# A change to a kernel

A Trainium2 kernel in raw Bass. Each change is traced through the code before it is run; then its result is given, and at the end why.

## The inputs

From the reference program:

~~~python
kernel_name = 'mk_recurrent_d1_jaxref_r8_3ba47d'
~~~

The reference program's inputs, by name, type and shape:

~~~text
L0_attn_hidden_states: float32 [1, 1024, 512]
L0_attn_in_proj_w: float32 [18560, 512]
L0_attn_conv_w: float32 [10240, 1, 4]
L0_attn_conv_b: float32 [10240]
L0_attn_dt_bias: float32 [128]
L0_attn_A_log: float32 [128]
L0_attn_D: float32 [128]
L0_attn_norm_w: float32 [8192]
L0_attn_out_proj_w: float32 [512, 8192]
L0_ffn_W: float32 [512, 512]
L0_ffn_b: float32 [512]
L0_ffn_A: float32 [4, 8, 512]
L0_ffn_Bm: float32 [4, 512, 8]
L0_ffn_Wr: float32 [4, 512]
~~~

## The kernel

This version passes the check below. Parts that the changes do not touch are left out, as marked.

~~~python
import concourse.bass as bass
from concourse import mybir
from contextlib import ExitStack
F32, F32R, BF16 = mybir.dt.float32, mybir.dt.float32r, mybir.dt.bfloat16
ALU, ACT, AX = mybir.AluOpType, mybir.ActivationFunctionType, mybir.AxisListType
P = 128
L, DIM, H, HD, G = 1024, 512, 128, 64, 8
C = L // P
KD = DIM // P
HH = 8
CH = HH * HD
TH = CH // P
NHG = H // HH
NX = H * HD // P
# ... lines 15 to 20 stand in the diff
UNITS = 2 * C
SEGK = 3 + 3 * HH
TMW = 4 * C * HH
PLAN = [[("x", 0)], [("g", 0)], [("x", 1)], [("g", 1)], [("x", 2)], [("g", 2)], [("x", 3)], [("g", 3)],
        [("B", 0)], [("C", 0)], [("x", 0)], [("g", 0), ("x", 1)], [("g", 1)], [("x", 2), ("g", 2)],
# ... lines 26 to 33 stand in the diff
    def __add__(self, n):
        return At(self.g, self.per, self.base + n)
    def __sub__(self, n):
        return At(self.g, self.per, self.base - n)
    def times(self, k):
        return At(self.g, self.per * k, self.base * k)
# ... lines 40 to 42 left out
    def __init__(self, kind, i, T, n, g, target, conv2, second=False):
        self.second = second
        self.conv2 = conv2
        self.kind, self.i, self.T, self.n, self.g, self.target = kind, i, T, n, g, target
        self.conv = kind != "g"
        self.slot = T.base % 2
def tiles_of_unit(g, u):
# ... lines 50 to 52 left out
    for v, row in enumerate(PLAN):
        for place, (kind, i) in enumerate(row):
            if v == u:
                T = At(g, 18, len(FIRST) + t)
# ... lines 57 to 71 left out
def build(nc, hidden, w_in, w_out, dt_par, d_vec, w_ffn, w_lr, bm_b, out):
    ctx = ExitStack()
    with ctx:
        def sb(name, shape, dt=F32):
            return ctx.enter_context(nc.sbuf_tensor(name, shape, dt))
        def sem(name):
            return ctx.enter_context(nc.semaphore(name))
# ... lines 79 to 85 stand in the diff
        w_raw = sb("w_raw", [P, 2, WROW])
        w_hi = sb("w_hi", [P, 2, KD, P], F32R)
        w_lo = sb("w_lo", [P, 2, KD, P], F32R)
        w_par = sb("w_par", [P, 2, 8])
        wo_raw = sb("wo_raw", [P, TH, DIM + 4])
        wo_hi = sb("wo_hi", [P, TH, DIM], F32R)
        wo_lo = sb("wo_lo", [P, TH, DIM], F32R)
        acc = sb("acc", [P, C, DIM])
        tm = sb("tm", [P, 2, 4, C, HH])
        d_bc = sb("d_bc", [P, 2, HH])
        b_nx = sb("b_nx", [P, C, P])
        c_nx = sb("c_nx", [P, C, P])
        g_nx = sb("g_nx", [P, C, P])
        b_cur = sb("b_cur", [P, C, P])
        c_cur = sb("c_cur", [P, C, P])
        g_cur = sb("g_cur", [P, C, P])
        raw = sb("raw", [P, L])
        cv = sb("cv", [P, L])
        xT = sb("xT", [P, L])
# ... lines 105 to 113 left out
        y_sb = sb("y_sb", [P, CH])
        junk = sb("junk", [P, CH], BF16)
        yg = sb("yg", [P, TH, P])
# ... lines 117 to 119 left out
        st_dec = sb("st_dec", [P, HH, HD])
        ident = sb("ident", [P, P])
# ... lines 122 to 124 left out
        rs = sb("rs", [P, 6, C])
# ... lines 126 to 131 left out
        pa = ctx.enter_context(nc.psum_tensor("pa", [P, 2, 512], F32))
        p_xb = ctx.enter_context(nc.psum_tensor("p_xb", [P, 4, P], F32))
        p_seg = ctx.enter_context(nc.psum_tensor("p_seg", [P, 512], F32))
        p_yd = ctx.enter_context(nc.psum_tensor("p_yd", [P, HH, HD], F32))
        p_yo = ctx.enter_context(nc.psum_tensor("p_yo", [P, HH, HD], F32))
        p_st = ctx.enter_context(nc.psum_tensor("p_st", [P, HH, HD], F32))
        p_out = ctx.enter_context(nc.psum_tensor("p_out", [P, DIM], F32))
# ... lines 139 to 143 left out
        s_proj = sem("s_proj")
        s_pa = sem("s_pa")
        s_tap0 = sem("s_tap0")
        s_taps = sem("s_taps")
        s_silu = sem("s_silu")
        s_xb = sem("s_xb")
        s_xbv = sem("s_xbv")
# ... lines 151 to 162 left out
        s_xdt = sem("s_xdt")
        s_xdec = sem("s_xdec")
        s_xd = sem("s_xd")
# ... lines 166 to 177 left out
        s_op = sem("s_op")
        s_acc = sem("s_acc")
        s_bc = sem("s_bc")
# ... lines 181 to 189 stand in the diff
        s_std = sem("s_std")
        s_xn = sem("s_xn")
        s_xnt = sem("s_xnt")
        s_xhi = sem("s_xhi")
        s_xlo = sem("s_xlo")
        s_hi0 = sem("s_hi0")
        s_lo0 = sem("s_lo0")
# ... lines 197 to 201 left out
        s_cum = sem("s_cum")
        s_e = sem("s_e")
        s_mv0 = sem("s_mv0")
        s_part = sem("s_part")
        s_diag = sem("s_diag")
        s_tmt = sem("s_tmt")
        s_tmv = sem("s_tmv")
        s_lr = sem("s_lr")
        s_lrv = sem("s_lrv")
        s_lrt = sem("s_lrt")
        s_zero = sem("s_zero")
        s_lmx = sem("s_lmx")
        s_lex = sem("s_lex")
# ... lines 215 to 229 stand in the diff
        s_sum = [sem("s_sum0"), sem("s_sum1")]
        s_out = sem("s_out")
        def ge(eng, s, n):
            if isinstance(n, At):
                n = n.value()
            if not isinstance(n, int):
                eng.wait_ge(s, n)
            elif n > 0:
                eng.wait_ge(s, n)
# ... lines 239 to 245 left out
        def is_last(g):
            return isinstance(g, int) and g == G - 1
# ... lines 248 to 259 left out
        def early_split(g, u):
            nxt = [] if is_last(g) and u + 1 >= C else tiles_of_unit(g, u + 1)
            return nxt[:1] if len(made(g, u)) < 2 else []
        def later_split(g, u):
            nxt = [] if is_last(g) and u + 1 >= C else tiles_of_unit(g, u + 1)
# ... lines 265 to 270 stand in the diff
            return At(g, 2 * C - 2, (C - 1) * (u // C) + u % C)
        def decays_state(g, u):
            return At(g, 2 * C - 4, (C - 2) * (u // C) + u % C - 1)
        tmp = x_tm[:, 0].rearrange("p c n -> p (c n)").rearrange("p (a b) -> p a b", a=4)
        staging = x_tm[:, 1].rearrange("p c n -> p (c n)").rearrange("p (g q c h) -> p g q c h", g=NHG, q=4, c=C)
        mf = m_t[:].rearrange("p b h l -> p b (h l)")
        parts = m_t[:].rearrange("p b h l -> p (b h l)").bitcast(BF16)[:, 0:3 * L].rearrange("p (k l) -> p k l", k=3)
        st_flat = st[:].rearrange("p b h d -> p (b h d)")
        w_hi1 = w_hi[:, 1].rearrange("p k n -> p (k n)")[:, 0:KD * NLR]
# ... lines 280 to 294 stand in the diff
            def fixed(n):
                return n if isinstance(n, int) else sp.snap(n)
            def all_ge(*waits):
# ... lines 298 to 327 left out
            def load_wo(g, hg):
                all_ge((s_wohi, At(g, 2 * TH, hg * TH)), (s_wolo, At(g, 2 * TH, hg * TH)))
                src = w_out[bass.ds((g * 2 + hg) * TH, TH)].rearrange("t p n -> p t n")
                sp.dma_start(wo_raw[:], src).then_inc(s_wo, 16)
            def store_gate(t):
                ge(sp, s_pa, t.T.times(2) + 2)
                dst = sg_d[bass.ds(t.g * 2 + t.target, 1), :, :, t.i:t.i + 1].rearrange("a c p t l -> p (a c t) l")
                sp.dma_start(dst, sg_out[:].rearrange("p (c l) -> p c l", c=C)).then_inc(s_sgst, 16)
            def load_gate(g, u):
                if u % C == 0:
                    ge(sp, s_sgst, At(g, 8, 4 * (u // C) + 4).times(16))
                    sp.sem_inc(s_stored, 1)
                ge(sp, s_yg, unit(g, u) - 1)
# ... lines 341 to 381 stand in the diff
            sp.wait_ge(s_segst, 16)
            sp.wait_ge(s_const, 1)
# ... lines 384 to 386 left out
            load_half_group(0, 0)
            for t in first[EARLY + 4:]:
# ... lines 389 to 396 stand in the diff
            def body(g):
                for u in range(UNITS):
                    if u > 0:
                        gates = [t for t in made(g, u - 1) if not t.conv]
                    else:
                        gates = [] if is_first(g) else tiles_of_unit(g - 1, UNITS - 1)
# ... lines 403 to 409 left out
                    if u == 2:
                        load_wo(g, 1)
                    if u == C + 1 and not is_last(g):
                        load_half_group(g + 1, 0)
                    if u == C + 2 and not is_last(g):
                        load_wo(g + 1, 0)
# ... lines 416 to 425 stand in the diff
                sp.dma_start(ov[:, c], acc[:, c]).then_inc(s_out, 16)
            sp.wait_ge(s_out, 16 * C)
        @block.gpsimd
        def _(pool):
            def split_lo(t):
                ge(pool, s_whi, t.T + 1)
                ge(pool, s_taps, t.conv2.times(3))
                pool.tensor_tensor(w_lo[:, t.slot].rearrange("p k n -> p (k n)"), w_raw[:, t.slot, 0:KD * P],
                                   w_hi[:, t.slot].rearrange("p k n -> p (k n)").bitcast(F32),
                                   ALU.subtract).then_inc(s_wlo, 1)
                pool.tensor_copy(w_par[:, t.slot], w_raw[:, t.slot, KD * P:WROW]).then_inc(s_wpar, 1)
            def x_factors(g, u):
                g, u = (g + 1, 0) if u == UNITS else (g, u)
                c, b, hb = u % C, u % 2, u // C
# ... lines 440 to 449 left out
                pool.tensor_tensor(xdt[:, b], xv, bc(0), ALU.mult).then_inc(s_xdt, 1)
# ... lines 451 to 454 left out
            def d_factor(g, u):
                g, u = (g + 1, 0) if u == UNITS else (g, u)
                c, hb = u % C, u // C
# ... lines 458 to 460 left out
                pool.tensor_tensor(xd[:], xv, d_bc[:, hb, :][:, :, None].to_broadcast([P, HH, HD]),
                                   ALU.mult).then_inc(s_xd, 1)
            def decay_state(g, u):
                c, hb = u % C, u // C
# ... lines 465 to 467 left out
            def y_lo(U):
                ge(pool, s_yhi, U + 1)
                pool.tensor_tensor(yg_lo[:], yg[:], yg_hi[:].bitcast(F32), ALU.subtract).then_inc(s_ylo, 1)
            pool.memset(ident[:], 0.0).then_inc(s_set, 1)
# ... lines 472 to 476 left out
            pool.memset(lgT[NE * NR:NE * NR + 1, :], 1.0).then_inc(s_set, 1)
            pool.wait_ge(s_set, 6)
            pool.affine_select(out=ident[:], in_=ident[:], compare_op=ALU.not_equal, fill=1.0,
                               base=0, pattern=[[-1, P]], channel_multiplier=1).then_inc(s_set, 1)
            pool.affine_select(out=mask[:], in_=mask[:], compare_op=ALU.is_ge, fill=0.0,
                               base=0, pattern=[[1, P]], channel_multiplier=-1).then_inc(s_set, 1)
            for b in range(2):
                pool.affine_select(out=seg_r[:, b], in_=seg_r[:, b], compare_op=ALU.is_ge, fill=0.0,
                                   base=-3, pattern=[[-3, HH], [0, P]], channel_multiplier=1).then_inc(s_set, 1)
                pool.wait_ge(s_set, 9 + 2 * b)
                pool.affine_select(out=seg_r[:, b], in_=seg_r[:, b], compare_op=ALU.is_ge, fill=0.0,
                                   base=5, pattern=[[3, HH], [0, P]], channel_multiplier=-1).then_inc(s_set, 1)
            pool.wait_ge(s_set, 12)
            pool.nop().then_inc(s_const, 1)
            pool.wait_ge(s_hi0, 1)
            pool.tensor_tensor(w_lo[:, 0].rearrange("p k n -> p (k n)"), w_raw[:, 0, 0:KD * P],
                               w_hi[:, 0].rearrange("p k n -> p (k n)").bitcast(F32), ALU.subtract).then_inc(s_lo0, 1)
            pool.wait_ge(s_hi0, 2)
            pool.tensor_tensor(w_lo1, w_raw[:, 1, 0:KD * NLR], w_hi1.bitcast(F32), ALU.subtract).then_inc(s_lo0, 1)
# ... lines 496 to 503 stand in the diff
            pool.wait_ge(s_cum, 1)
            for k in range(3):
# ... lines 506 to 508 left out
                if k < 2:
                    pool.tensor_tensor(st_flat, rest, parts[:, k], ALU.subtract).then_inc(s_pool, 1)
# ... lines 511 to 515 left out
            def body(g):
                for u in range(UNITS):
# ... lines 518 to 524 left out
                    if not (is_last(g) and u == UNITS - 1):
                        x_factors(g, u + 1)
                    for t in later_split(g, u):
# ... lines 528 to 539 stand in the diff
                ge(act, s_raw[t.slot], At(t.g, 9, (t.T.base // 2) + 1).times(16))
                ge(act, s_proj, (t.T - 1).times(2))
                act.activation(w_hi[:, t.slot].rearrange("p k n -> p (k n)"), w_raw[:, t.slot, 0:KD * P],
                               ACT.Copy).then_inc(s_whi, 1)
            def from_psum(t, b):
                ge(act, s_proj, t.T.times(2) + (b + 1))
                cs = slice(b * 512, b * 512 + 512)
                if t.conv:
                    if b == 0:
                        ge(act, s_taps, t.n.times(3))
                    act.activation(raw[:, cs], pa[:, b], ACT.Copy).then_inc(s_pa, 1)
                else:
                    if b == 0:
                        ge(act, s_sgst, t.n.times(16))
                    act.activation(sg_out[:, cs], pa[:, b], ACT.Silu).then_inc(s_pa, 1)
            def tap0(t):
                ge(act, s_wpar, t.T + 1)
                ge(act, s_pa, t.T.times(2) + 2)
                ge(act, s_silu, t.n)
                act.activation(cv[:], raw[:], ACT.Identity, scale=w_par[:, t.slot, 3:4],
                               bias=w_par[:, t.slot, 4:5]).then_inc(s_tap0, 1)
            def silu(t):
                if t.conv:
                    ge(act, s_taps, (t.n + 1).times(3))
                    ge(act, s_xb, t.n.times(2))
                    dst = c_nx[:].rearrange("p c l -> p (c l)") if t.kind == "C" else xT[:]
                    if t.kind == "C":
                        ge(act, s_bc, At(t.g, 3, 3 if t.target else 0))
                    act.activation(dst, cv[:], ACT.Silu).then_inc(s_silu, 1)
# ... lines 569 to 582 left out
            def y_hi(U):
                ge(act, s_yg, U + 1)
                ge(act, s_op, U)
                act.activation(yg_hi[:], yg[:], ACT.Copy).then_inc(s_yhi, 1)
            def square(g, u):
# ... lines 588 to 590 left out
                act.activation(junk[:], y_sb[:], ACT.Square, accum_out=sq[:, u:u + 1]).then_inc(s_sq, 1)
            def split_wo(g, hg):
                ge(act, s_wo, At(g, 32, 16 * hg + 16))
                ge(act, s_op, unit(g, hg * C))
                for i in range(TH):
                    act.activation(wo_hi[:, i], wo_raw[:, i, 0:DIM], ACT.Copy,
                                   scale=wo_raw[:, i, DIM:DIM + 1]).then_inc(s_wohi, 1)
            act.wait_ge(s_mv, C)
            act.activation(rs[:, 1], rs[:, 0], ACT.Sqrt).then_inc(s_std, 1)
            act.wait_ge(s_wdt, 32)
            act.activation(w_hi[:, 0].rearrange("p k n -> p (k n)"), w_raw[:, 0, 0:KD * P], ACT.Copy).then_inc(s_hi0, 1)
            act.wait_ge(s_wlr, 16)
            act.activation(w_hi1, w_raw[:, 1, 0:KD * NLR], ACT.Copy).then_inc(s_hi0, 1)
# ... lines 604 to 611 stand in the diff
            first = first_tiles()
            split_hi(first[0])
            act.wait_ge(s_abs, 1)
            act.activation(tmp[:, 3], tmp[:, 2], ACT.Exp, scale=-1.0).then_inc(s_u, 1)
            act.wait_ge(s_lr, 1)
# ... lines 617 to 629 stand in the diff
                split_hi(first[t.T.base + 2])
                if t is first[0]:
                    act.preload_act_table(ACT.Exp)
# ... lines 633 to 652 stand in the diff
                    split_hi(first[t.T.base + 2])
                else:
                    for n in tiles_of_unit(0, 0):
                        if n.T.base == t.T.base + 2:
# ... lines 657 to 669 stand in the diff
                    now = made(g, u)
                    more = not (is_last(g) and u == UNITS - 1)
# ... lines 672 to 675 left out
                    if now:
# ... lines 677 to 685 left out
                    if more:
                        seg_relu(g, u + 1, 1)
                        act.preload_act_table(ACT.Exp)
                        seg_exp(g, u + 1)
                    if now:
                        act.preload_act_table(ACT.Silu)
                    for t in later_split(g, u):
                        split_hi(t)
# ... lines 694 to 706 stand in the diff
        def _(dve):
            steps = [0]
            def link(ins):
                steps[0] += 1
                ins.then_inc(s_dve, 1)
# ... lines 712 to 718 left out
            def taps(t):
                ge(dve, s_tap0, t.n + 1)
                for j in range(1, TAPS):
                    if j > 1:
                        ge(dve, s_taps, t.n.times(3) + (j - 1))
                    dve.scalar_tensor_tensor(out=cv[:, j:L], in0=raw[:, 0:L - j],
                                             scalar=w_par[:, t.slot, 3 - j:4 - j], in1=cv[:, j:L],
                                             op0=ALU.mult, op1=ALU.add).then_inc(s_taps, 1)
            def take_xb(t, b):
                ge(dve, s_xb, t.n.times(2) + (b + 1))
                cs = slice(4 * b, 4 * b + 4)
                if t.kind == "x":
# ... lines 731 to 743 stand in the diff
                g, u = (g + 1, 0) if u == UNITS else (g, u)
                U = unit(g, u)
                for b in range(2):
                    ge(dve, s_exp, U.times(2) + (b + 1))
# ... lines 748 to 750 left out
            def combine(g, u):
                c, hb = u % C, u // C
                U = unit(g, u)
                ge(dve, s_xd, U + 1)
                if c:
# ... lines 756 to 761 left out
                    dve.tensor_tensor(t1[:], t1[:], xd[:], ALU.add).then_inc(s_t1, 1)
# ... lines 763 to 766 left out
                dve.tensor_tensor(y_sb[:].rearrange("p (h d) -> p h d", h=HH), p_yd[:], t1[:] if c else xd[:],
                                  ALU.add).then_inc(s_y, 1)
                if c < C - 1:
                    ge(dve, s_stm, leaves_state(g, u) + 1)
                    if c == 0:
                        ins = dve.tensor_copy(st[:, 1], p_st[:])
                    else:
                        ge(dve, s_sdec, decays_state(g, u) + 1)
                        ins = dve.tensor_tensor(st[:, (u + 1) % 2], p_st[:], st_dec[:], ALU.add)
                    ins.then_inc(s_st, 1)
            def add_out(c, U):
                ge(dve, s_op, U + 1)
                ge(dve, s_acc, U - (C - 1))
                dve.tensor_tensor(acc[:, c], p_out[:], acc[:, c], ALU.add).then_inc(s_acc, 1)
# ... lines 781 to 789 left out
            def split_wo(g, hg):
                for i in range(TH):
                    ge(dve, s_wohi, At(g, 2 * TH, hg * TH + i + 1))
                    dve.scalar_tensor_tensor(out=wo_lo[:, i], in0=wo_raw[:, i, 0:DIM],
                                             scalar=wo_raw[:, i, DIM:DIM + 1], in1=wo_hi[:, i].bitcast(F32),
                                             op0=ALU.mult, op1=ALU.subtract).then_inc(s_wolo, 1)
            def take_over(dst, src, read, n_read, written, n_written):
                ge(dve, read, n_read)
                ge(dve, written, n_written)
                dve.tensor_copy(dst[:], src[:]).then_inc(s_bc, 1)
# ... lines 800 to 805 left out
            dve.tensor_scalar(rs[:, 0], mv[:, :, 1], EPS, None, ALU.add).then_inc(s_mv, C)
            dve.wait_ge(s_std, 1)
            rsqrt(0)
            for c in range(C):
                dve.tensor_scalar(acc[:, c], acc[:, c], mv[:, c, 0:1], rs[:, 5, c:c + 1],
                                  ALU.subtract, ALU.mult).then_inc(s_xn, 1)
            for c in range(C):
                dve.wait_ge(s_xhi, c + 1)
                dve.tensor_tensor(xn_lo[:, :, c * P:(c + 1) * P], in_banks[c % 4],
                                  xn_hi[:, :, c * P:(c + 1) * P].bitcast(F32), ALU.subtract).then_inc(s_xlo, 1)
# ... lines 816 to 826 left out
            dve.wait_ge(s_lrt, 1)
            link(dve.tensor_copy(lr.rearrange("p c n -> p (c n)"), p_xb[:].rearrange("p a b -> p (a b)")[:, 0:C * NLR]))
            link(dve.tensor_reduce(out=lmax[:, 0], in_=lr[:, :, NE * NR:NLR], op=ALU.max, axis=AX.X))
            dve.tensor_tensor(lexp[:], lr[:, :, NE * NR:NLR], lmax[:, 0, :][:, :, None].to_broadcast([P, C, NE]),
                              ALU.subtract).then_inc(s_lmx, 1)
# ... lines 832 to 837 left out
            link(dve.tensor_tensor(lexp[:], lexp[:], lmax[:, 3, :][:, :, None].to_broadcast([P, C, NE]), ALU.mult))
            dve.tensor_tensor(lg, lr[:, :, 0:NE * NR].rearrange("p c (e r) -> p c e r", e=NE),
                              lexp[:][:, :, :, None].to_broadcast([P, C, NE, NR]), ALU.mult).then_inc(s_lg, 1)
            for n in (13, 11, 9, 7, 5, 3):
                link(dve.scalar_tensor_tensor(out=mf[:, 0], in0=mf[:, 0], scalar=1.0 / n, in1=mf[:, 1],
# ... lines 843 to 849 stand in the diff
                                          op0=ALU.mult, op1=ALU.add))
            link(dve.tensor_scalar(tmp[:, 3], tmp[:, 0], par[:, 3:4], None, ALU.mult))
            link(dve.memset(cv[:], 1.0))
            link(dve.memset(cv[:].rearrange("p (c l) -> p c l", c=C)[:, :, 0:1], 0.0))
            dve.tensor_tensor_scan(tmp[:, 1], cv[:], tmp[:, 3], 0.0, ALU.mult, ALU.add).then_inc(s_cum, 1)
            dve.wait_ge(s_cum, 1)
            cum = tmp[:, 1].rearrange("p (c l) -> p c l", c=C)
            dve.tensor_tensor(tmp[:, 3].rearrange("p (c l) -> p c l", c=C),
                              cum[:, :, P - 1:P].to_broadcast([P, C, P]), cum, ALU.subtract).then_inc(s_cum, 1)
            dve.wait_ge(s_e, 2)
            dve.tensor_tensor(tmp[:, 3].rearrange("p (c h) -> p c h", c=C),
                              ident[:][:, None, :].to_broadcast([P, C, P]),
                              tmp[:, 2].rearrange("p (c l) -> p c l", c=C)[:, :, P - 1:P].to_broadcast([P, C, P]),
                              ALU.mult).then_inc(s_diag, 1)
            for n in range(8):
                q, b = n // 2, n % 2
                dve.wait_ge(s_tmt, n + 1)
                bank = (p_st if b else p_yd)[:].rearrange("p h d -> p (h d)")
# ... lines 868 to 888 stand in the diff
            def body(g):
                for u in range(UNITS):
                    U = unit(g, u)
                    now = made(g, u)
# ... lines 893 to 905 left out
                    if u == UNITS - 1 and not is_last(g):
                        take_over(g_cur, g_nx, s_m, unit(g, UNITS).times(2), s_xbv, At(g, 20, 2 * (6 + 6)))
                        dve.wait_ge(s_bc, 3 * g + 4)
# ... lines 909 to 914 left out
                    if u == UNITS - 1 and not is_last(g):
                        take_over(b_cur, b_nx, s_stm, leaves_state(g, UNITS), s_xbv, At(g, 20, 2 * (6 + 5)))
                        take_over(c_cur, c_nx, s_yo, leaves_state(g, UNITS), s_silu, At(g, 10, 6 + 6))
                ge(dve, s_sq, unit(g, UNITS))
                dve.tensor_tensor(sq_tot[:], sq_tot[:], sq[:, 0:C], ALU.add).then_inc(s_sqh, 1)
                dve.wait_ge(s_sqh, 2 * g + 1)
                dve.tensor_tensor(sq_tot[:], sq_tot[:], sq[:, C:UNITS], ALU.add).then_inc(s_sqh, 1)
                dve.wait_ge(s_sqh, 2 * g + 2)
            groups(dve, body)
# ... lines 924 to 941 stand in the diff
                n = len(parts_)
                for i, (a, b) in enumerate(parts_):
                    ins = pe.matmul(out, a, b, start=first and i == 0, stop=last and i == n - 1)
                return ins
            def project(t, b):
                if b == 0:
                    ge(pe, s_wlo, t.T + 1)
                ge(pe, s_pa, t.T.times(2) + b - 1)
                ps = [(w[:, t.slot, k], x[:, k, b * 512:b * 512 + 512]) for k in range(KD)
                      for w, x in ((w_hi, xn_hi), (w_hi, xn_lo), (w_lo, xn_hi))]
                three(pa[:, b], ps, True, True).then_inc(s_proj, 1)
# ... lines 953 to 965 stand in the diff
                U = unit(g, u)
                if b == 0:
# ... lines 968 to 970 left out
                ge(pe, s_relu, U.times(2) + b - (1 if is_last(g) and u > C + 1 else 0))
# ... lines 972 to 976 left out
            def chunk(g, u):
# ... lines 978 to 982 left out
                for h in range(HH):
                    ins = pe.matmul(p_yd[:, h], m_t[:, b, h], xdt[:, b, h], start=True, stop=True)
                ins.then_inc(s_yd, 1)
# ... lines 986 to 997 left out
            def transpose_y(g, u):
# ... lines 999 to 1001 left out
                for i in range(TH):
                    ins = pe.transpose(p_yo[:].rearrange("p h d -> p (h d)")[:, i * P:(i + 1) * P],
                                       y_sb[:, i * P:(i + 1) * P], ident[:])
                ins.then_inc(s_yt, 1)
            def project_out(U, wo_count):
# ... lines 1007 to 1009 left out
                ps = [(y[:, i], w[:, i]) for i in range(TH)
                      for y, w in ((yg_hi, wo_hi), (yg_hi, wo_lo), (yg_lo, wo_hi))]
                three(p_out[:], ps, True, True).then_inc(s_op, 1)
            pe.wait_ge(s_const, 1)
            for c in range(C):
# ... lines 1015 to 1017 left out
                for k in range(KD):
                    ins = pe.transpose(in_banks[c % 4][:, k], acc[:, c, k * P:(k + 1) * P], ident[:])
                ins.then_inc(s_xnt, 1)
            pe.wait_ge(s_lo0, 1)
            for b in range(2):
                pe.wait_ge(s_xlo, C // 2 * (b + 1))
                ps = [(w[:, 0, k], x[:, k, b * 512:b * 512 + 512]) for k in range(KD)
                      for w, x in ((w_hi, xn_hi), (w_hi, xn_lo), (w_lo, xn_hi))]
                ins = three(pa[:, b], ps, True, True)
            ins.then_inc(s_dtp, 1)
            pe.wait_ge(s_lo0, 2)
            for b in range(2):
                ps = [(w[:, k * NLR:(k + 1) * NLR], x[:, k, b * 512:b * 512 + 512]) for k in range(KD)
# ... lines 1031 to 1045 stand in the diff
            project(first[0], 1)
            pe.wait_ge(s_lrv, 2)
            for c in range(C):
# ... lines 1049 to 1073 stand in the diff
                if q < 3:
                    src = (tmp[:, 0], tmp[:, 2], cv[:])[q]
                    for i in range(4):
                        ins = pe.transpose(bank[:, i * P:(i + 1) * P], src[:, (4 * b + i) * P:(4 * b + i + 1) * P],
                                           ident[:])
# ... lines 1079 to 1099 stand in the diff
                    more = not (is_last(g) and u == UNITS - 1)
                    now = made(g, u)
                    if now:
                        project(now[0], 0)
                    if more:
                        segment(g, u + 1, 0)
                    if now:
                        project(now[0], 1)
                    if more:
                        segment(g, u + 1, 1)
                    chunk(g, u)
# ... lines 1111 to 1116 stand in the diff
                        transpose_out(t, 1)
                    transpose_y(g, u)
                    for t in now[1:]:
# ... lines 1120 to 1125 stand in the diff
    import concourse.bacc as bacc
    from concourse import mybir as mb
    from concourse.bass_utils import run_bass_kernel_spmd as run
# ... lines 1129 to 1143 left out
    w_ffn = pre("ffn_W").reshape(DIM, KD, P).transpose(2, 1, 0)
    lr_rows = np.concatenate([pre("ffn_A").reshape(NE * NR, DIM), pre("ffn_Wr")], axis=0)
    w_lr = lr_rows.reshape(NLR, KD, P).transpose(2, 1, 0).reshape(P, KD * NLR)
    bm_b = np.concatenate([pre("ffn_Bm").transpose(0, 2, 1).reshape(NE * NR, DIM), pre("ffn_b")[None]], axis=0)
# ... lines 1148 to 1157 left out
~~~

## The check

Each version is built for the chip and then run in the instruction-level simulator with its race detector on. The run must end, and the outputs must be finite and agree with the reference within bounds. A version can fail by a data race, a semaphore race, a deadlock, NaN or inf, wrong values, a read of memory that it has not written, or a refusal by the build. The simulator fills memory that was never written with NaN and refuses most reads of bytes that still belong to an earlier tile.

## Change 1, to the kernel above

~~~diff
--- before.py
+++ after.py
@@ -15,6 +15,7 @@
 WROW = KD * P + 8
 TAPS = 4
 EPS = 1e-5
+FH = DIM // 2
 NE, NR = 4, 8
 NLR = NE * NR + NE
 LORA_SCALE = 2.0
@@ -26,8 +27,6 @@
         [("x", 3)], [("g", 3)]]
 FIRST = [("g", 0), ("g", 1), ("g", 2), ("B", 0), ("C", 0), ("x", 0), ("x", 1), ("x", 2), ("x", 3), ("g", 3)]
 EARLY = 3
-FFN_EARLY = 4
-FFN_AT = 0
 class At:
     def __init__(self, g, per, base):
         self.g, self.per, self.base = g, per, base
@@ -79,7 +78,7 @@
         seg_d = nc.dram_tensor("seg_d", [H, 3, L], BF16).ap()
         tm_d = nc.dram_tensor("tm_d", [NHG, P, TMW], F32).ap()
         sg_d = nc.dram_tensor("sg_d", [NHG, C, P, TH, P], F32).ap()
-        ffn_d = nc.dram_tensor("ffn_d", [C, P, DIM], F32).ap()
+        lg_d = nc.dram_tensor("lg_d", [NE * NR + 1, L], F32).ap()
         xn_hi = sb("xn_hi", [P, KD, L], F32R)
         xn_lo = sb("xn_lo", [P, KD, L], F32R)
         x_tm = sb("x_tm", [P, 2, C, CH])
@@ -181,9 +180,7 @@
         s_sqh = sem("s_sqh")
         s_hid = [sem(f"s_hid{i}") for i in range(4)]
         s_wdt = sem("s_wdt")
-        s_wff = sem("s_wff")
         s_wlr = sem("s_wlr")
-        s_bmb = sem("s_bmb")
         s_set = sem("s_set")
         s_const = sem("s_const")
         s_mv = sem("s_mv")
@@ -215,15 +212,17 @@
         s_lg = sem("s_lg")
         s_lgt = sem("s_lgt")
         s_lgv = sem("s_lgv")
-        s_ff = sem("s_ff")
-        s_ffs = sem("s_ffs")
-        s_ffst = [sem("s_ffst0"), sem("s_ffst1")]
+        s_lgst = sem("s_lgst")
         s_segst = sem("s_segst")
         s_tmst = sem("s_tmst")
         s_dve = sem("s_dve")
         s_pool = sem("s_pool")
-        s_res = sem("s_res")
-        s_ffld = [sem("s_ffld0"), sem("s_ffld1")]
+        s_fwld = sem("s_fwld")
+        s_fwhi = sem("s_fwhi")
+        s_fwlo = sem("s_fwlo")
+        s_ff = sem("s_ff")
+        s_ffs = sem("s_ffs")
+        s_res = [sem("s_res0"), sem("s_res1")]
         s_rms = sem("s_rms")
         s_rsd = sem("s_rsd")
         s_fin = sem("s_fin")
@@ -265,6 +264,8 @@
             return nxt[1:] if len(made(g, u)) < 2 else nxt
         def seg_bank(g, u, b):
             return pa[:, b] if is_last(g) and u > C else p_seg[:]
+        def xb_bank(t, b):
+            return p_xb[:] if t.target or b == 0 else in_banks[2]
         def with_state(g, u):
             return At(g, 2 * C - 2, (C - 1) * (u // C) + u % C - 1)
         def leaves_state(g, u):
@@ -280,15 +281,24 @@
         w_lo1 = w_lo[:, 1].rearrange("p k n -> p (k n)")[:, 0:KD * NLR]
         lgT = c_cur[:].rearrange("p c n -> p (c n)")[0:NE * NR + 1, :]
         lr_cm = raw[0:NLR, :]
-        ff_out = [yg[:].rearrange("p t l -> p (t l)"), st_dec[:].rearrange("p h d -> p (h d)")]
         in_banks = [p_xb[:], p_seg[:].rearrange("p (k l) -> p k l", k=KD),
                     p_yd[:].rearrange("p h d -> p (h d)").rearrange("p (k l) -> p k l", k=KD),
                     p_st[:].rearrange("p h d -> p (h d)").rearrange("p (k l) -> p k l", k=KD)]
+        lgt_banks = [p_seg[0:NE * NR, :], p_yd[:].rearrange("p h d -> p (h d)")[0:NE * NR, :]]
         lr_banks = [p_yd[:].rearrange("p h d -> p (h d)")[0:NLR, :], p_st[:].rearrange("p h d -> p (h d)")[0:NLR, :]]
         ones = b_cur[:, 0]
         lr = t1[:].rearrange("p h d -> p (h d)")[:, 0:C * NLR].rearrange("p (c n) -> p c n", c=C)
         lg = xd[:].rearrange("p h d -> p (h d)")[:, 0:C * NE * NR].rearrange("p (c e r) -> p c e r", c=C, e=NE)
-        bmb = y_sb[0:NE * NR + 1, :]
+        fw_hi = w_hi[:].rearrange("p s k n -> p (s k n)").rearrange("p (k n) -> p k n", k=KD)
+        fw_lo = w_lo[:].rearrange("p s k n -> p (s k n)").rearrange("p (k n) -> p k n", k=KD)
+        def fw_raw(h, q):
+            return (b_nx, c_nx)[q][:].rearrange("p c l -> p (c l)").rearrange("p (k n) -> p k n", k=2
+                                                                              )[:, :, h * FH:(h + 1) * FH]
+        lg_end = g_nx[:].rearrange("p c l -> p (c l)")[0:NE * NR + 1, :]
+        bmb = raw[0:NE * NR + 1, 0:DIM]
+        ffn_bank = p_xb[:].rearrange("p a b -> p (a b)").rearrange("p (m n) -> p m n", m=2)
+        TILES = 2 * NX + 2 * G
+        CONV = NX + 2 * G
         block = ctx.enter_context(nc.Block())
         @block.sync
         def _(sp):
@@ -341,41 +351,42 @@
                 src = sg_d[bass.ds(g * 2 + u // C, 1), u % C].rearrange("a p t l -> (a p) t l")
                 sp.dma_start(sg_in[:, u % 2], src).then_inc(s_sgld[u % 2], 16)
             hv = hidden.rearrange("a (c p) n -> p (a c) n", p=P)
-            def load_end(n):
-                ge(sp, s_xd, (G - 1) * UNITS + C + n)
-                if n == 1:
-                    for b in range(2):
-                        sp.wait_ge(s_ffst[b], 8 * C)
-                    sp.dma_start(x_tm[:, 0], hv).then_inc(s_res, 16)
-                if n > 2:
-                    sp.wait_ge(s_ffld[(n - 1) % 2], 16 * ((n - 1) // 2))
-                sp.dma_start(x_tm[:, 1, n - 1], ffn_d[n - 1]).then_inc(s_ffld[(n - 1) % 2], 16)
+            def load_ffn():
+                sp.wait_ge(s_bc, 3 * G)
+                sp.wait_ge(s_lgst, 16)
+                for t, k in ((b_nx, 0), (c_nx, 2)):
+                    sp.dma_start(t[:].rearrange("p c l -> p (c l)").rearrange("p (k n) -> p k n", k=2),
+                                 w_ffn[:, k:k + 2]).then_inc(s_fwld, 16)
+                sp.dma_start(lg_end, lg_d).then_inc(s_fwld, 16)
+            def load_end():
+                sp.wait_ge(s_taps, 3 * CONV)
+                sp.dma_start(bmb, bm_b).then_inc(s_fwld, 16)
+            def load_residual(c):
+                n = (G - 1) * UNITS + C + c + 1
+                sp.wait_ge(s_xdt, n)
+                sp.wait_ge(s_xd, n)
+                if c >= 2:
+                    sp.wait_ge(s_res[c % 2], 16 * (c // 2))
+                sp.dma_start(x_tm[:, 1, c], hv[:, c]).then_inc(s_res[c % 2], 16)
             for i in range(4):
                 sp.dma_start(acc[:, 2 * i:2 * i + 2], hv[:, 2 * i:2 * i + 2]).then_inc(s_hid[i], 16)
             sp.dma_start(w_raw[:, 0], w_in[2 * NX + 2 * G]).then_inc(s_wdt, 16)
             sp.dma_start(par[:, 0:2], dt_par).then_inc(s_wdt, 16)
             sp.dma_start(w_raw[:, 1, 0:KD * NLR], w_lr).then_inc(s_wlr, 16)
-            sp.dma_start(wo_raw[:, :, 0:DIM], w_ffn).then_inc(s_wff, 16)
-            sp.dma_start(bmb, bm_b).then_inc(s_bmb, 16)
-            def store_ffn(c):
-                sp.wait_ge(s_ffs, c + 1)
-                sp.dma_start(ffn_d[c], ff_out[c % 2]).then_inc(s_ffst[c % 2], 16)
+            load_wo(0, 0)
             first = first_tiles()
             sp.wait_ge(s_lo0, 2)
             for t in first[0:2]:
                 load_tile(t)
-            sp.wait_ge(s_lo0, 3)
-            load_wo(0, 0)
             load_tile(first[2])
             for t in first[3:EARLY + 3]:
                 load_tile(t)
                 store_gate(first[t.T.base - 3])
             load_tile(first[EARLY + 3])
-            for c in range(FFN_EARLY - 1):
-                store_ffn(c)
+            sp.wait_ge(s_lgv, 2)
+            sp.dma_start(lg_d, lgT).then_inc(s_lgst, 16)
             sp.wait_ge(s_part, 3)
             sp.dma_start(seg_d.rearrange("h k l -> h k l"), parts).then_inc(s_segst, 16)
-            store_ffn(FFN_EARLY - 1)
             sp.wait_ge(s_tmv, 8)
             sp.dma_start(tm_d.rearrange("g p n -> p g n"), staging.rearrange("p g q c h -> p g (q c h)")
                          ).then_inc(s_tmst, 16)
@@ -389,8 +400,6 @@
                 load_tile(t)
             for t in tiles_of_unit(0, 0):
                 load_tile(t)
-            for c in range(FFN_EARLY, C):
-                store_ffn(c)
             store_gate(first[-1])
             for t in tiles_of_unit(0, 1):
                 load_tile(t)
@@ -416,10 +425,14 @@
                     if not (is_last(g) and u + 2 >= C):
                         for t in tiles_of_unit(g, u + 2):
                             load_tile(t)
+                    if is_last(g) and u == 2:
+                        load_ffn()
+                    if is_last(g) and u == C:
+                        load_end()
                     if is_last(g) and u > C:
-                        load_end(u - C)
+                        load_residual(u - C - 1)
             groups(sp, body)
-            load_end(C)
+            load_residual(C - 1)
             ov = out.rearrange("a (c p) n -> p (a c) n", p=P)
             for c in range(C):
                 sp.wait_ge(s_sum[c % 2], c // 2 + 1)
@@ -496,8 +509,6 @@
             pool.wait_ge(s_xnt, C)
             pool.memset(acc[:], 0.0).then_inc(s_zero, 1)
             pool.memset(sq_tot[:], 0.0).then_inc(s_zero, 1)
-            pool.wait_ge(s_hi0, 3)
-            pool.tensor_tensor(wo_lo[:], wo_raw[:, :, 0:DIM], wo_hi[:].bitcast(F32), ALU.subtract).then_inc(s_lo0, 1)
             first = first_tiles()
             for t in first[:EARLY + 2]:
                 split_lo(t)
@@ -528,12 +539,18 @@
                         split_lo(t)
                     if not (is_last(g) and u == UNITS - 1):
                         d_factor(g, u + 1)
+                    if is_last(g) and u in (C, C + 4):
+                        for q in range(2):
+                            n = 2 * (u // (C + 4)) + q
+                            pool.wait_ge(s_fwhi, n + 1)
+                            pool.tensor_tensor(fw_lo[:, 2 * q:2 * q + 2], fw_raw(n // 2, q),
+                                               fw_hi[:, 2 * q:2 * q + 2].bitcast(F32), ALU.subtract).then_inc(s_fwlo, 1)
             groups(pool, body)
             y_lo(At(0, 0, G * UNITS - 1))
-            pool.wait_ge(s_res, 16)
             for c in range(0, C, 2):
+                pool.wait_ge(s_res[0], 16 * (c // 2 + 1))
                 pool.wait_ge(s_fin, c + 1)
-                pool.tensor_tensor(acc[:, c], acc[:, c], x_tm[:, 0, c], ALU.add).then_inc(s_sum[0], 1)
+                pool.tensor_tensor(acc[:, c], acc[:, c], x_tm[:, 1, c], ALU.add).then_inc(s_sum[0], 1)
         @block.scalar
         def _(act):
             def split_hi(t):
@@ -604,8 +621,6 @@
             for c in range(C):
                 act.wait_ge(s_xnt, c + 1)
                 act.activation(xn_hi[:, :, c * P:(c + 1) * P], in_banks[c % 4], ACT.Copy).then_inc(s_xhi, 1)
-            act.wait_ge(s_wff, 16)
-            act.activation(wo_hi[:], wo_raw[:, :, 0:DIM], ACT.Copy).then_inc(s_hi0, 1)
             act.activation(par[:, 2:3], par[:, 1:2], ACT.Exp).then_inc(s_a, 1)
             act.wait_ge(s_dtp, 1)
             act.activation(tmp[:, 0], pa_flat, ACT.Identity, bias=par[:, 0:1]).then_inc(s_z, 1)
@@ -617,13 +632,6 @@
             for b in range(2):
                 act.activation(lr_cm[:, b * 512:b * 512 + 512], lr_banks[b], ACT.Copy).then_inc(s_lrv, 1)
             split_hi(first[1])
-            def ffn_silu(c):
-                act.wait_ge(s_ff, c + 1)
-                if c >= 2:
-                    act.wait_ge(s_ffst[c % 2], 16 * (c // 2))
-                bank = p_out[:] if c % 2 else p_yo[:].rearrange("p h d -> p (h d)")
-                act.activation(ff_out[c % 2], bank, ACT.Silu).then_inc(s_ffs, 1)
-            act.preload_act_table(ACT.Silu)
             for t in first[:EARLY]:
                 from_psum(t, 0)
                 from_psum(t, 1)
@@ -633,20 +641,18 @@
                     act.wait_ge(s_lmx, 1)
                     act.activation(lexp[:], lexp[:], ACT.Exp).then_inc(s_lex, 1)
                     act.preload_act_table(ACT.Silu)
-            for c in range(FFN_EARLY - 2):
-                ffn_silu(c)
             act.preload_act_table(ACT.Exp)
             act.wait_ge(s_cum, 1)
             act.activation(tmp[:, 2], tmp[:, 1], ACT.Exp).then_inc(s_e, 1)
             act.wait_ge(s_cum, 2)
             act.activation(cv[:], tmp[:, 3], ACT.Exp).then_inc(s_e, 1)
             act.preload_act_table(ACT.Silu)
-            for c in range(FFN_EARLY - 2, FFN_EARLY):
-                ffn_silu(c)
-            act.wait_ge(s_tmt, 8)
+            act.wait_ge(s_lrt, 1)
             for t in first[EARLY:]:
                 from_psum(t, 0)
                 from_psum(t, 1)
+                if t is first[EARLY]:
+                    act.wait_ge(s_tmt, 6)
                 if t.conv:
                     tap0(t)
                 if t.T.base + 2 < len(first):
@@ -657,13 +663,23 @@
                             split_hi(n)
                 if t.conv:
                     silu(t)
-                c = t.T.base - FFN_AT
-                if FFN_EARLY <= c < C:
-                    ffn_silu(c)
             act.wait_ge(s_segst, 16)
             seg_relu(0, 0, 0)
             seg_relu(0, 0, 1)
             seg_exp(0, 0)
+            def ffn_silu(j):
+                n = (G - 1) * UNITS + C
+                act.wait_ge(s_ff, j + 1)
+                act.wait_ge(s_xdt, n)
+                act.wait_ge(s_xd, n)
+                act.activation(x_tm[:, 0, 2 * (j % 4):2 * (j % 4) + 2, j // 4 * FH:(j // 4 + 1) * FH],
+                               ffn_bank, ACT.Silu).then_inc(s_ffs, 1)
+            def split_ffn(h):
+                act.wait_ge(s_fwld, 64)
+                if h == 0:
+                    act.wait_ge(s_proj, 2 * TILES)
+                for q in range(2):
+                    act.activation(fw_hi[:, 2 * q:2 * q + 2], fw_raw(h, q), ACT.Copy).then_inc(s_fwhi, 1)
             def body(g):
                 for u in range(UNITS):
                     U = unit(g, u)
@@ -694,13 +710,15 @@
                     square(g, u)
                     if now and now[0].conv:
                         silu(now[0])
+                    if is_last(g) and u > C:
+                        act.preload_act_table(ACT.Silu)
+                        ffn_silu(u - C - 1)
                     y_hi(U)
-                    for t in now[1:]:
-                        from_psum(t, 0)
-                        from_psum(t, 1)
-                        if t.conv:
-                            tap0(t)
+                    if is_last(g) and u in (C, C + 4):
+                        split_ffn(u // (C + 4))
             groups(act, body)
+            ffn_silu(C - 1)
+            act.preload_act_table(ACT.Sqrt)
             act.wait_ge(s_rms, 1)
             act.activation(rs[:, 1], rs[:, 0], ACT.Sqrt).then_inc(s_rsd, 1)
         @block.vector
@@ -731,13 +749,13 @@
                     hb = t.target % 2
                     if b == 0:
                         ge(dve, s_xd, unit(t.g, (t.target - 1) * C))
-                    ins = dve.tensor_copy(x_tm[:, hb, cs, t.i * P:(t.i + 1) * P], p_xb[:])
+                    ins = dve.tensor_copy(x_tm[:, hb, cs, t.i * P:(t.i + 1) * P], xb_bank(t, b))
                 elif t.kind == "B":
                     if b == 0:
                         ge(dve, s_bc, At(t.g, 3, 3 if t.target else 0))
-                    ins = dve.tensor_copy(b_nx[:, cs], p_xb[:])
+                    ins = dve.tensor_copy(b_nx[:, cs], xb_bank(t, b))
                 else:
-                    ins = dve.tensor_tensor(g_nx[:, cs], p_xb[:],
+                    ins = dve.tensor_tensor(g_nx[:, cs], xb_bank(t, b),
                                             mask[:][:, None, :].to_broadcast([P, 4, P]), ALU.mult)
                 ins.then_inc(s_xbv, 1)
             def masked(g, u):
@@ -843,7 +861,7 @@
                                               op0=ALU.add, op1=ALU.mult))
             for b in range(2):
                 dve.wait_ge(s_lgt, b + 1)
-                dve.tensor_copy(lgT[0:NE * NR, b * 512:b * 512 + 512], p_seg[0:NE * NR, :]).then_inc(s_lgv, 1)
+                dve.tensor_copy(lgT[0:NE * NR, b * 512:b * 512 + 512], lgt_banks[b]).then_inc(s_lgv, 1)
             link(dve.scalar_tensor_tensor(out=mf[:, 0], in0=mf[:, 0], scalar=1.0, in1=cv[:],
                                           op0=ALU.add, op1=ALU.mult))
             link(dve.scalar_tensor_tensor(out=tmp[:, 0], in0=mf[:, 0], scalar=2.0, in1=tmp[:, 1],
@@ -868,21 +886,17 @@
                 dst = staging[:, :, q, 4 * b:4 * b + 4].rearrange("p g c h -> p c g h")
                 dve.tensor_copy(dst, bank.rearrange("p (c g h) -> p c g h", c=4, g=NHG)).then_inc(s_tmv, 1)
             first = first_tiles()
-            older = prev = None
+            prev = None
             for t in first[EARLY:]:
-                if older is not None:
-                    take_xb(older, 1)
                 if t.conv:
                     taps(t)
                 if prev is not None:
                     take_xb(prev, 0)
-                older, prev = prev, (t if t.conv else None)
-            take_xb(older, 1)
+                    take_xb(prev, 1)
+                prev = t if t.conv else None
             dve.wait_ge(s_zero, 2)
-            for b in range(2):
-                dve.wait_ge(s_ffst[b], 8 * C)
             take_over(b_cur, b_nx, s_tmt, 8, s_xbv, 2)
-            take_over(c_cur, c_nx, s_ff, C, s_silu, 2)
+            take_over(c_cur, c_nx, s_lgst, 16, s_silu, 2)
             take_over(g_cur, g_nx, s_tmt, 8, s_xbv, 4)
             dve.wait_ge(s_bc, 3)
             masked(0, 0)
@@ -924,18 +938,18 @@
             dve.tensor_scalar(rs[:, 0], sq_tot[:], 1.0 / (H * HD), EPS, ALU.mult, ALU.add).then_inc(s_rms, 1)
             dve.wait_ge(s_rsd, 1)
             rsqrt(1)
-            dve.wait_ge(s_res, 16)
             dve.wait_ge(s_acc, G * UNITS - 1)
             for c in range(C):
                 if c == C - 1:
                     add_out(c, At(0, 0, G * UNITS - 1))
                     dve.wait_ge(s_acc, G * UNITS)
-                dve.wait_ge(s_ffld[c % 2], 16 * (c // 2 + 1))
-                dve.scalar_tensor_tensor(out=acc[:, c], in0=acc[:, c], scalar=rs[:, 5, c:c + 1], in1=x_tm[:, 1, c],
+                dve.wait_ge(s_ffs, C // 2 + c // 2 + 1)
+                dve.scalar_tensor_tensor(out=acc[:, c], in0=acc[:, c], scalar=rs[:, 5, c:c + 1], in1=x_tm[:, 0, c],
                                          op0=ALU.mult, op1=ALU.mult).then_inc(s_fin, 1)
                 if c % 2:
+                    dve.wait_ge(s_res[1], 16 * (c // 2 + 1))
                     dve.wait_ge(s_fin, c + 1)
-                    dve.tensor_tensor(acc[:, c], acc[:, c], x_tm[:, 0, c], ALU.add).then_inc(s_sum[1], 1)
+                    dve.tensor_tensor(acc[:, c], acc[:, c], x_tm[:, 1, c], ALU.add).then_inc(s_sum[1], 1)
         @block.tensor
         def _(pe):
             def three(out, parts_, first, last):
@@ -953,13 +967,14 @@
             def transpose_out(t, b):
                 if b == 0:
                     ge(pe, s_silu, t.n + 1)
-                ge(pe, s_xbv, t.n.times(2) + b)
+                bank = xb_bank(t, b)
+                ge(pe, s_xbv, t.n.times(2) + b - (0 if t.target else 1))
                 for i in range(4):
                     c = 4 * b + i
                     if t.kind == "C":
-                        ins = pe.matmul(p_xb[:, i], xT[:, c * P:(c + 1) * P], c_nx[:, c], start=True, stop=True)
+                        ins = pe.matmul(bank[:, i], xT[:, c * P:(c + 1) * P], c_nx[:, c], start=True, stop=True)
                     else:
-                        ins = pe.transpose(p_xb[:, i], xT[:, c * P:(c + 1) * P], ident[:])
+                        ins = pe.transpose(bank[:, i], xT[:, c * P:(c + 1) * P], ident[:])
                 ins.then_inc(s_xb, 1)
             def segment(g, u, b):
                 g, u = (g + 1, 0) if u == UNITS else (g, u)
@@ -1031,15 +1046,6 @@
                       for w, x in ((w_hi1, xn_hi), (w_hi1, xn_lo), (w_lo1, xn_hi))]
                 ins = three(lr_banks[b], ps, True, True)
             ins.then_inc(s_lr, 1)
-            def ffn(c):
-                cs = slice(c * P, (c + 1) * P)
-                dst = p_out[:] if c % 2 else p_yo[:].rearrange("p h d -> p (h d)")
-                if c >= 2:
-                    pe.wait_ge(s_ffs, c - 1)
-                ps = [(x[:, k, cs], w[:, k]) for k in range(KD)
-                      for x, w in ((xn_hi, wo_hi), (xn_lo, wo_hi), (xn_hi, wo_lo))]
-                three(dst, ps, True, False)
-                pe.matmul(dst, lgT[:, cs], bmb, start=False, stop=True).then_inc(s_ff, 1)
             first = first_tiles()
             pe.wait_ge(s_z, 1)
             project(first[0], 0)
@@ -1049,25 +1055,19 @@
                 ins = pe.transpose(p_xb[:].rearrange("p a b -> p (a b)")[:, c * NLR:(c + 1) * NLR],
                                    lr_cm[:, c * P:(c + 1) * P], ident[0:NLR, 0:NLR])
             ins.then_inc(s_lrt, 1)
-            for t in first[1:EARLY]:
+            for t in first[1:EARLY + 1]:
                 project(t, 0)
                 project(t, 1)
-            pe.wait_ge(s_lg, 1)
-            for b in range(2):
-                if b:
-                    pe.wait_ge(s_lgv, b)
-                for i in range(4):
-                    ins = pe.transpose(p_seg[0:NE * NR, i * P:(i + 1) * P],
-                                       lg[:, 4 * b + i].rearrange("p e r -> p (e r)"), ident[:])
-                ins.then_inc(s_lgt, 1)
-            pe.wait_ge(s_lo0, 3)
-            pe.wait_ge(s_bmb, 16)
-            pe.wait_ge(s_lgv, 2)
-            for c in range(FFN_EARLY):
-                ffn(c)
-            pe.wait_ge(s_diag, 1)
+                if t is first[1]:
+                    pe.wait_ge(s_lg, 1)
+                    for b in range(2):
+                        for i in range(4):
+                            ins = pe.transpose(lgt_banks[b][:, i * P:(i + 1) * P],
+                                               lg[:, 4 * b + i].rearrange("p e r -> p (e r)"), ident[:])
+                        ins.then_inc(s_lgt, 1)
             for n in range(8):
                 q, b = n // 2, n % 2
+                pe.wait_ge(*((s_cum, 1), (s_e, 1), (s_e, 2), (s_diag, 1))[q])
                 bank = (p_st if b else p_yd)[:].rearrange("p h d -> p (h d)")
                 if n >= 2:
                     pe.wait_ge(s_tmv, n - 1)
@@ -1079,21 +1079,31 @@
                 else:
                     ins = pe.matmul(bank, ones, tmp[:, 3, b * 512:b * 512 + 512], start=True, stop=True)
                 ins.then_inc(s_tmt, 1)
-            older = conv = None
-            for t in first[EARLY:]:
+            pe.wait_ge(s_tmv, 8)
+            conv = first[EARLY]
+            for t in first[EARLY + 1:]:
                 project(t, 0)
-                if older is not None:
-                    transpose_out(older, 1)
                 project(t, 1)
-                c = t.T.base - FFN_AT
-                if FFN_EARLY <= c < C:
-                    ffn(c)
-                if conv is not None:
-                    transpose_out(conv, 0)
-                older, conv = conv, (t if t.conv else None)
-            transpose_out(older, 1)
+                transpose_out(conv, 0)
+                transpose_out(conv, 1)
+                conv = t
             segment(0, 0, 0)
             segment(0, 0, 1)
+            def ffn(j):
+                h = j // 4
+                pe.wait_ge(s_fwlo, 2 * h + 2)
+                if j == 0:
+                    pe.wait_ge(s_xbv, 2 * CONV)
+                else:
+                    pe.wait_ge(s_ffs, j)
+                for m in range(2):
+                    c = 2 * (j % 4) + m
+                    cs = slice(c * P, (c + 1) * P)
+                    ps = [(x[:, k, cs], w[:, k]) for k in range(KD)
+                          for x, w in ((xn_hi, fw_hi), (xn_lo, fw_hi), (xn_hi, fw_lo))]
+                    three(ffn_bank[:, m], ps, True, False)
+                    ins = pe.matmul(ffn_bank[:, m], lg_end[:, cs], bmb[:, h * FH:(h + 1) * FH], start=False, stop=True)
+                ins.then_inc(s_ff, 1)
             def body(g):
                 for u in range(UNITS):
                     U = unit(g, u)
@@ -1111,6 +1121,8 @@
                     before = conv_before(g, u)
                     for t in before:
                         transpose_out(t, 0)
+                    if is_last(g) and u > C:
+                        ffn(u - C - 1)
                     if not (is_first(g) and u == 0):
                         project_out(U - 1, At(g, 2 * TH, TH * ((u - 1) // C + 1)))
                     for t in before:
@@ -1120,6 +1132,7 @@
                         project(t, 0)
                         project(t, 1)
             groups(pe, body)
+            ffn(C - 1)
             project_out(At(0, 0, G * UNITS - 1), NHG * TH)
 def kernel(**inputs):
     import numpy as np
~~~

### Trace

1. Hunks in order.
 - Constants: `FH` = 256 added; `FFN_EARLY`, `FFN_AT` dropped. `PLAN` and `FIRST` rows stay.
 - DRAM: `ffn_d` replaced by `lg_d` [33, 1024]. Semaphores: `s_wff`, `s_bmb`, `s_ffst`, `s_ffld` gone; `s_lgst`, `s_fwld`, `s_fwhi`, `s_fwlo`, a pair `s_res` added.
 - `xb_bank`: target 0 with b = 1 uses `in_banks[2]`, which is `p_yd`. New views: `lgt_banks`, `fw_hi`, `fw_lo`, `fw_raw`, `lg_end`, `bmb`, `ffn_bank`.
 - Sync engine: `load_ffn`, `load_end`, `load_residual`; early `load_wo(0, 0)`; store of `lgT`.
 - Pool: FFN low split moved to the last group at u = 8 and 12; final sum uses `x_tm[:, 1]`.
 - Scalar: prologue FFN dropped; `s_tmt` wait becomes 6 after the first evacuation; `ffn_silu`, `split_ffn` added; in the body the loop `for t in now[1:]` with `from_psum` and `tap0` is deleted.
 - Vector: `lgt_banks[b]`, pairwise `take_xb`, end reads changed.
 - Tensor: tile 3 projected early, logits transposed after tile 1, per-stage waits for the time-major transposes, `ffn(j)` in the last group.

2. Prologue on the tensor queue. `for t in first[1:EARLY + 1]` projects tiles 1, 2, 3. Project(1,0) waits `s_pa` 1, project(3,1) waits 6. Scalar supplies 2 each from tiles 0, 1, 2. After tile 1 the queue waits `s_lg` 1. Scalar's `lexp` exponential follows `split_hi(first[2])` in the tile-0 branch; that needs `s_proj` 2 and the load of tile 2, whose sync-queue place is before any logits wait. No cycle there.

3. Are the two logits banks free? `p_yd` and `p_st` were `lr_banks`, and the queue has passed `s_lrv` 2. `p_seg` was read for `xn_hi` and `xn_lo`; both `s_xlo` waits passed. The next `p_yd` write is time-major n = 0, behind `s_cum` 1, which the vector engine increments after its `lgT` copies on its strict FIFO with the drain between ops. Closed.

4. Time-major stage. q = 0 reads `tmp[:, 0]` after `s_cum` 1; q = 1 reads `tmp[:, 2]` after `s_e` 1; q = 2 reads `cv` after `s_e` 2; q = 3 after `s_diag` 1. Bank reuse waits `s_tmv` n − 1. Scalar's `tap0` of tile 3 overwrites `cv`, after `s_tmt` 6, which covers n = 4, 5. `raw` is overwritten after `s_lrt` 1, covering the `lr_cm` reads. Closed.

5. `xb_bank` in the prologue. Convolution number n: b = 0 waits `s_xbv` 2n − 1, b = 1 waits 2n. The previous `p_xb` read is increment 2(n−1)+1 = 2n − 1, the previous `p_yd` read is 2n. For n = 0 `pe.wait_ge(s_tmv, 8)` frees `p_yd`. The loop ends at tile 9 (`g`, 3) and transposes tile 8, so six tiles give 12 increments. On the vector side taps(4) comes before take_xb(3); taps needs only scalar's `tap0`. No cycle.

6. `lg_d` store: the sync queue waits `s_lgv` 2. The ones row was written by pool before `s_const`, and `s_const` reaches the store through the tensor queue's transposes and the vector copies. `take_over(c_cur, ..., s_lgst, 16, ...)` guards the overwrite of `lgT`. Closed.

7. The deleted scalar loop. The removed lines are:
 `for t in now[1:]:` / `from_psum(t, 0)` / `from_psum(t, 1)` / `if t.conv:` / `tap0(t)`.
 Is there ever a second tile in a unit? `PLAN` row 11 is `[("g", 0), ("x", 1)]` and row 13 is `[("x", 2), ("g", 2)]`. The tensor body still holds, at its end, a loop `for t in now[1:]:` with `project(t, 0)` and `project(t, 1)`. So second tiles are still projected into `pa`.

8. Does another line evacuate them? The diff adds no `from_psum` call. Some scalar body lines (672 to 675, 677 to 685) are left out, but they are unchanged. In the passing kernel each tile T must add exactly two to `s_pa`, since `project` waits `t.T.times(2) + b - 1` and `store_gate` waits `t.T.times(2) + 2`. The deleted loop made the two for a second tile; a copy elsewhere would have put the count two ahead in the passing version. So nothing else supplies them.

9. Group 0 by numbers. `T = At(g, 18, len(FIRST) + t)` with 10 first tiles. Rows 0 to 7 give t = 0 to 7, B is 8, C 9, x0 10, and row 11 gives g0 t = 11 (T = 21) and x1 t = 12 (T = 22). At u = 11 scalar evacuates T = 21 and `s_pa` is 2 × 22 = 44. The tensor queue projects T = 22: b = 0 waits 43, b = 1 waits 44, both met; `s_proj` reaches 46. Scalar has no evacuation for T = 22, so `s_pa` stays 44.

10. At u = 12 `now[0]` is g1, T = 23. `project(now[0], 0)` waits `s_pa` ≥ 46 + 0 − 1 = 45. Scalar's next evacuation is `from_psum` of T = 23, which waits `s_proj` ≥ 46 + 1 = 47. The tensor queue can reach 47 only past its wait for 45. Each holds the other. The vector engine's taps for x1 wait `s_tap0` as well, which also lost its increment. The stop is certain on every schedule, in the first group.

11. Remaining places, briefly. Counts: TILES = 144 = 10 + 7 × 18 + 8, CONV = 80 = 6 + 70 + 4, consistent with `s_proj` 288 and `s_xbv` 160 had every tile been evacuated. `ffn_bank` in `p_xb` holds two 256-column groups; m = 1 starts after m = 0 finishes, so clearing the written bits leaves the finished data as it is, as the Trainium skill's page on PSUM says bits and not data are cleared. `ffn(j)` waits `s_ffs` j before reusing the bank. These run only in the last group and are never reached.

12. Weighing. The prologue's new waits close in steps 2 to 6. The lost evacuation of second tiles in step 10 is met first and is certain: the tensor queue waits `s_pa` 45 with 44 reached, scalar waits `s_proj` 47 with 46 reached. The forecast is a deadlock; the only doubt is in the left-out scalar lines, which the balance of counts argues against.

Verdict before the run: it deadlocks (chance of passing: 4 in 100).

### Result

The version deadlocked.

~~~text
DeadlockException: Deadlock detected!
simulate(): machine quiescent with 32 timeline(s) still parked — deadlock:
  core 0 I-1368: parked on SemWait { wait: SyncWait { sync_type: semaphore, id: 102, ant_name: Some("s_whi"), wait_mode: sem_ge_imm, wait_value: Some(25), wait_reg: None }, receive_overhead_ns: 8 }
  core 0 I-238: parked on SemWait { wait: SyncWait { sync_type: semaphore, id: 103, ant_name: Some("s_wlo"), wait_mode: sem_ge_imm, wait_value: Some(25), wait_reg: None }, receive_overhead_ns: 0 }
  core 0 I-2608: parked on SemWait { wait: SyncWait { sync_type: semaphore, id: 123, ant_name: Some("s_seg"), wait_mode: sem_ge_imm, wait_value: Some(27), wait_reg: None }, receive_overhead_ns: 4 }
  core 0 I-4587: parked on SemWait { wait: SyncWait { sync_type: semaphore, id: 107, ant_name: Some("s_tap0"), wait_mode: sem_ge_imm, wait_value: Some(14), wait_reg: None }, receive_overhead_ns: 7 }
  core 0 I-7548: parked on SemWait { wait: SyncWait { sync_type: semaphore, id: 106, ant_name: Some("s_pa"), wait_mode: sem_ge_imm, wait_value: Some(45), wait_reg: None }, receive_overhead_ns: 29 }
[cut]
~~~

## Trying a fix

Steps 7 to 10 found it: `s_pa` 45 is the parked wait of `project` for tile 23, and `s_tap0` 14 is `taps` for x1 (n = 13). Scalar likely parks on `s_seg` 27, before step 10's `s_proj` 47. Second tiles need `from_psum` and `tap0` back after `y_hi(U)`.

~~~diff
--- before.py
+++ after.py
@@ -715,4 +715,9 @@
                         ffn_silu(u - C - 1)
                     y_hi(U)
+                    for t in now[1:]:
+                        from_psum(t, 0)
+                        from_psum(t, 1)
+                        if t.conv:
+                            tap0(t)
                     if is_last(g) and u in (C, C + 4):
                         split_ffn(u // (C + 4))
~~~

With the loop back, tile 22 adds its two to `s_pa`, giving 46, and x1 gets its `s_tap0`. The last group has only eight tiles, one per unit, so the loop never meets `split_ffn`. The risk is the end stage, which the deadlock hid: the reuse of `p_xb`, `w_hi` and `x_tm` there. Its printed waits close when counted, although some left-out readers cannot be checked. Chance of passing: 85 in 100.

The patched version passed the check.

The run confirms that the second tiles' evacuation and `tap0` were all that the check found missing; the end stage, whose left-out readers the forecast could not check, passed with it, though no run tested its hunks alone, and the patched version was not run on a chip. The patch cures the fault: the five deleted lines return and the rest of the change stays. The reading of `s_seg` 27 as scalar's remains a guess at left-out lines.

## Why change 1 failed

The deciding rule is the code's own arithmetic: every tile projected into `pa` must add two to `s_pa`: the first half of the next tile's projection waits for the first of them, and the second half for the second. Before the change the deleted loop on scalar paired with tensor's `for t in now[1:]:`, and nothing else supplied those increments. A chip would hang too: the Trainium skill's page on debugging hangs lists an unsatisfiable set of semaphore waits as a cause.

The trace in hindsight. The forecast was right. Steps 7 to 10 decided it, and their counts hold, as do 144 and 80 in step 11.

Step 12 is likely false in "scalar waits `s_proj` 47": the run shows a wait for `s_seg` 27, likely scalar's, met before the evacuation of T = 23. Step 10 is true of the call it names, scalar's next evacuation, but scalar likely stops before reaching it.

Step 3 leans on "the drain between ops". The Trainium skill's page on VectorE calls that drain a start-to-start gap and not a fence for data, so it would not prove that a written value can be read. Step 3 needs only that the copies out of `p_yd` have ended before tensor writes it again, and the passing run reported no race there.

Step 8 reasoned about left-out scalar lines by balance of counts, and the result settles that doubt: no other line evacuates. The trace named no second fault, and the patched version showed none.

To carry over. When a hunk deletes a consumer loop on one engine, look for the matching producer loop on another engine, and count the semaphore that ties the two at the first pass in which the deleted loop would have run; here that is the first unit whose list holds a second item.
